# A change to a kernel

A Trainium2 kernel in Tile. Each change is traced through the code before it is run; then its result is given, and at the end why.

## The kernel

This version passes the check below. Parts that the changes do not touch are left out, as marked.

~~~python
from contextlib import ExitStack
import concourse.bass as bass
import concourse.tile as tile
from concourse import mybir
from concourse.masks import make_identity
from concourse._compat import with_exitstack
F32 = mybir.dt.float32
BF16 = mybir.dt.bfloat16
I32 = mybir.dt.int32
U8 = mybir.dt.uint8
U16 = mybir.dt.uint16
AF = mybir.ActivationFunctionType
ALU = mybir.AluOpType
AX = mybir.AxisListType
BIG = 2.0 ** 100
LN_EPS = 1e-5
COS_EPS = 1e-8
THRESHOLD = 0.1
SUM_MAX = 2.0 ** 60
class Weights:
    BLOCKS = ((0, 0), (1, 0), (1, 1), (0, 1))
    def __init__(self, nc, const, a):
        P, D, DH = 128, a["x"].shape[2], 64
        self.nc, self.const, self.a = nc, const, a
        self.ident = const.tile([P, P], F32, name="ident")
        make_identity(nc, self.ident)
        self.gt = const.tile([P, P], F32, name="gt")
# ... lines 28 to 30 left out
        self.gb = const.tile([P, D // P], F32, name="gb")
        nc.scalar.dma_start(out=self.gb, in_=a["gcn_map_b"].rearrange("(c p) -> p c", p=P))
        self.ident_b = const.tile([P, P], BF16, name="ident_b")
        nc.vector.tensor_copy(self.ident_b, self.ident)
        self.below = const.tile([P, 1], F32, name="below")
        nc.vector.memset(self.below, -THRESHOLD)
        self.ones = const.tile([P, DH], F32, name="ones")
        nc.vector.memset(self.ones, 1.0)
        self.blk32 = const.tile([P, 32], F32, name="blk32")
# ... lines 40 to 42 left out
        self.two = const.tile([P, 2, 32], F32, name="two")
# ... lines 44 to 46 left out
        self.wc = const.tile([P, 7, D // P // 2, D // 2], F32, name="wc")
        self.bc = const.tile([P, D], F32, name="bc")
    def load_w(self, key, name):
        ap = self.a[key]
        t = self.const.tile([128, ap.shape[0] // 128, ap.shape[1]], F32, name=name)
        self.nc.sync.dma_start(out=t, in_=ap.rearrange("(c p) f -> p c f", p=128))
        return t
    def load_seven(self, keys, name):
        aps = [self.a[k] for k in (keys if isinstance(keys, tuple) else (keys, keys))]
        half = aps[0].shape[0] // 2
        t = self.const.tile([128, 7, half // 128, half], F32, name=name)
        for n, (i, j) in enumerate(self.BLOCKS):
            f = 0 if isinstance(keys, tuple) else j * half
            block = aps[j][i * half:(i + 1) * half, f:f + half]
            self.nc.sync.dma_start(out=t[:, n], in_=block.rearrange("(c p) f -> p c f", p=128))
        return t
    def finish_seven(self, t):
        sub = self.nc.vector.tensor_sub
        sub(t[:, 5], t[:, 2], t[:, 3])
        sub(t[:, 3], t[:, 3], t[:, 0])
        sub(t[:, 4], t[:, 2], t[:, 3])
        sub(t[:, 6], t[:, 1], t[:, 4])
    def load_b(self, key, name):
        ap = self.a[key]
        t = self.const.tile([128, ap.shape[0] // 128], F32, name=name)
        self.nc.scalar.dma_start(out=t, in_=ap.rearrange("(c p) -> p c", p=128))
        return t
    def load_map(self):
        self.wm, self.bm = self.load_seven("map_wT", "wm"), self.load_b("map_b", "bm")
    def load_scores(self):
        self.wq, self.bq = self.load_seven("q_wT", "wq"), self.load_b("q_b", "bq")
        self.wk, self.bk = self.load_seven("k_wT", "wk"), self.load_b("k_b", "bk")
    def load_rest(self):
        self.wv1 = self.load_w("Wv", "wv1")
        self.wqk1 = self.load_seven(("Wq", "Wk"), "wqk1")
        self.wo1 = self.load_w("Wo", "wo1")
        bo = self.a["bo"]
        self.bo_b = self.const.tile([128, bo.shape[0]], F32, name="bo_b")
        self.nc.sync.dma_start(out=self.bo_b, in_=bass.AP(tensor=bo.tensor, offset=bo.offset,
                                                            ap=[[0, 128], [1, bo.shape[0]]]))
    def load_folded(self, gws):
        gw = self.a["gcn_map_w"].rearrange("(c p) f -> p c f", p=128)
        for k, t in enumerate(gws):
            self.nc.sync.dma_start(out=t, in_=gw[:, 2 * k:2 * k + 2, :])
    def fold(self, gws, bank, put):
        nc, P = self.nc, 128
        NKC = self.gb.shape[1]
        for c in range(NKC):
            p = bank(f"p_wc{c}", [P, NKC * P])
            for k in range(NKC):
                nc.tensor.matmul(p[:, k * P:(k + 1) * P], gws[k // 2][:, k % 2, c * P:(c + 1) * P], self.gt,
                                 start=True, stop=True)
            put(c, p)
    def fold_bias(self, gbb, bank):
        nc, P = self.nc, 128
        NKC = self.gb.shape[1]
        nc.vector.tensor_copy(gbb, self.gb[:, :, None].to_broadcast([P, NKC, P]))
        p = bank("p_bc", [P, NKC * P])
        for k in range(NKC):
            nc.tensor.matmul(p[:, k * P:(k + 1) * P], gbb[:, k, :], self.gt, start=True, stop=True)
        nc.vector.tensor_copy(self.bc, p)
    def put_seven(self, c, p):
        i, k = divmod(c, self.wc.shape[2])
        half = self.wc.shape[3]
        for j in range(2):
            self.nc.scalar.copy(self.wc[:, self.BLOCKS.index((i, j)), k, :], p[:, j * half:(j + 1) * half])
@with_exitstack
def fast_path(ctx, tc, a, w, chk, out):
    nc = tc.nc
    x, adj = a["x"], a["adj"]
    B, S, D = x.shape
    P, DH = 128, 64
    H0, NKC = D // DH, D // P
    INNER = a["Wq"].shape[1]
    H1, NIC = INNER // DH, INNER // P
    NT = S // P
    SCALE = DH ** -0.5
    io = ctx.enter_context(tc.tile_pool(name="io", bufs=4))
    sb2 = ctx.enter_context(tc.tile_pool(name="sb2", bufs=2))
    sb1 = ctx.enter_context(tc.tile_pool(name="sb1", bufs=1))
    small = ctx.enter_context(tc.tile_pool(name="small", bufs=4))
    dram = ctx.enter_context(tc.tile_pool(name="dram", bufs=2, space=bass.MemoryType.DRAM))
    ring = ctx.enter_context(tc.tile_pool(name="ring", bufs=8, space=bass.MemoryType.PSUM))
    x_t = x.rearrange("b (t p) d -> b p t d", p=P)
    adj_t = adj.rearrange("b (t p) c -> b p t c", p=P)
    out_t = out.rearrange("b (t p) d -> b p t d", p=P)
    def bank(name, shape=(P, 2, S), dtype=F32):
        return ring.tile(list(shape), dtype, tag="bank", name=name)
    class Graph:
        pass
    def load(i):
        g = Graph()
        g.i, g.last, g.e, g.d, g.far = i, i == B - 1, {}, {}, {}
        g.xs = io.tile([P, NT, D], F32, tag="xs", name=f"xs{i}")
        nc.sync.dma_start(out=g.xs, in_=x_t[i])
        g.ad = io.tile([P, NT, S], U8, tag="ad", name=f"ad{i}", bufs=3)
        nc.sync.dma_start(out=g.ad, in_=adj_t[i])
        return g
    def moments(g, tag):
        st = small.tile([P, NT, 6], F32, tag="st", name=f"st{tag}")
        g.mv = small.tile([P, NT, 2], F32, tag="mv", name=f"mv{tag}")
        for t in range(NT):
            nc.vector.bn_stats(st[:, t, :], g.xs[:, t, :])
            nc.vector.bn_aggr(g.mv[:, t, :], st[:, t, :])
        g.rs = small.tile([P, NT], F32, tag="rs", name=f"rs{tag}")
        nc.vector.tensor_scalar_add(g.rs, g.mv[:, :, 1], LN_EPS)
    def deviations(g):
        nc.scalar.activation(g.rs, g.rs, AF.Sqrt)
        nc.vector.reciprocal(g.rs, g.rs)
    def normalized(g, tag):
        g.xn = []
        for t in range(NT):
            xn = sb2.tile([P, D], F32, tag="xn", name=f"xn{tag}_{t}")
            nc.vector.tensor_scalar(xn, g.xs[:, t, :], g.mv[:, t, 0:1], g.rs[:, t:t + 1],
                                    op0=ALU.subtract, op1=ALU.mult)
            g.xn.append(xn)
    def turned(g, tag, home):
        hT = sb1.tile([P, NKC, S], F32, tag=home, name=f"hT{tag}")
        for t, xn in enumerate(g.xn):
            p = bank(f"p_t{tag}_{t}", [P, NKC, P])
            for c in range(NKC):
                nc.tensor.transpose(p[:, c, :], xn[:, c * P:(c + 1) * P], w.ident)
            nc.scalar.activation(hT[:, :, t * P:(t + 1) * P], p, AF.Relu)
        return hT
    def shifts(g, tag):
        deviations(g)
        g.shift = small.tile([P, NT], F32, tag="shift", name=f"shift{tag}")
        nc.vector.scalar_tensor_tensor(g.shift, g.mv[:, :, 0], -1.0, g.rs, op0=ALU.mult, op1=ALU.mult)
        g.flat = sb1.tile([P, NT, 2, D], U16, tag="kT", name=f"flat{tag}")
        g.turn = sb1.tile([P, 2, NKC, S], U16, tag="nT", name=f"turn{tag}")
    def sent(g, tag, t):
        xn = sb2.tile([P, D], F32, tag="xn", name=f"xn{tag}_{t}")
        nc.scalar.activation(xn, g.xs[:, t, :], AF.Relu, bias=g.shift[:, t:t + 1], scale=g.rs[:, t:t + 1])
        bits = xn.bitcast(U16).rearrange("p (d k) -> p k d", k=2)
        for k in range(2):
            nc.scalar.copy(g.flat[:, t, k, :], bits[:, k, :])
            nc.sync.dma_start_transpose(out=g.turn[:, k, :, t * P:(t + 1) * P], in_=g.flat[:, t, k, :])
    def joined(g, tag):
        g.hT = sb1.tile([P, NKC, S], F32, tag="hT", name=f"hT{tag}")
        g.bits = g.hT.bitcast(U16).rearrange("p c (q k) -> p k c q", k=2)
    def join(g, k):
        nc.scalar.copy(g.bits[:, k], g.turn[:, k])
    HC = NKC // 2
    def left_factors(src, tag, name):
        a = [src[:, HC * k:HC * (k + 1), t * P:(t + 1) * P] for t in range(2) for k in range(2)]
        ss = sb1.tile([P, 4, HC, P], F32, tag=tag, name=f"{tag}{name}")
        nc.gpsimd.tensor_add(ss[:, 0], a[2], a[3])
        nc.gpsimd.tensor_sub(ss[:, 1], ss[:, 0], a[0])
        nc.gpsimd.tensor_sub(ss[:, 2], a[0], a[2])
        nc.gpsimd.tensor_sub(ss[:, 3], a[1], ss[:, 1])
        return a + [ss[:, k] for k in range(4)]
    def seven_products(left, wt, bias, dst, name, tokens_first=False):
        a11, a12, a21, a22, s1, s2, s3, s4 = left
        opened = set()
        def product(p, region, block, src):
            for c in range(HC):
                if tokens_first:
                    nc.tensor.matmul(region, src[:, c, :], wt[:, block, c, :],
                                     start=p not in opened, stop=True, skip_group_check=True)
                    opened.add(p)
                    continue
                for f in range(HC):
                    nc.tensor.matmul(region[:, f, :], wt[:, block, c, f * P:(f + 1) * P], src[:, c, :],
                                     start=p not in opened, stop=True, skip_group_check=True)
                    opened.add(p)
        shape = [P, HC * P] if tokens_first else [P, HC, P]
        def biased(region, features, what):
            t = sb2.tile(shape, F32, tag=f"u{what}", name=f"u{what}{name}")
            if bias is None:
                nc.scalar.copy(t, region)
                return t
            if tokens_first:
                nc.vector.tensor_add(t, region, bias[:, features * HC * P:(features + 1) * HC * P])
                return t
            for f in range(HC):
                m = HC * features + f
                nc.scalar.activation(t[:, f, :], region[:, f, :], AF.Identity, bias=bias[:, m:m + 1])
            return t
        def out(tokens, features, x, y):
            if tokens_first:
                d = dst[:, tokens, HC * P * features:HC * P * (features + 1)]
            else:
                d = dst[:, HC * features:HC * (features + 1), tokens * P:(tokens + 1) * P]
            nc.vector.tensor_add(d, x, y)
        p24 = bank(f"{name}_24", [P, 2] + shape[1:])
        product("24", p24[:, 0], 1, a12)
        if tokens_first:
            yield
        product("24", p24[:, 1], 6, a22)
        p2 = biased(p24[:, 0], 0, 2)
        p4 = biased(p24[:, 1], 0, 4)
        yield
        pz = bank(f"{name}_z", shape)
        product("z", pz, 0, a11)
        out(0, 0, pz, p2)
        p53 = bank(f"{name}_53", [P, 2] + shape[1:])
        product("53", p53[:, 0], 3, s1)
        product("53", p53[:, 1], 2, s4)
        p5 = biased(p53[:, 0], 1, 5)
        yield
        product("z", pz, 4, s2)
        u4 = sb1.tile(shape, F32, tag="uu", name=f"uu{name}")
        nc.vector.tensor_add(u4, pz, p5)
        out(0, 1, p53[:, 1], u4)
        yield
        product("z", pz, 5, s3)
        out(1, 1, pz, p5)
        out(1, 0, pz, p4)
        yield
    def edges(g):
        adb = sb1.tile([P, NT, S], BF16, tag="adb", name=f"adb{g.i}")
        nc.gpsimd.tensor_scalar(adb, g.ad, -1.0, 1.0, op0=ALU.mult, op1=ALU.add)
        g.keep = small.tile([P, NT], F32, tag="keep", name=f"keep{g.i}")
        nc.gpsimd.tensor_copy(g.keep, adb[:, :, 0])
        g.mask = sb2.tile([P, NT, S], BF16, tag="mask", name=f"mask{g.i}", bufs=3)
        for t in range(NT):
            nc.sync.dma_start_transpose(out=g.mask[:, :, t * P:(t + 1) * P], in_=adb[:, t, :])
    def mapped(g):
        g.mT = sb1.tile([P, NKC, S], F32, tag="mT", name=f"mT{g.i}")
        return seven_products(g.left_h, w.wm, w.bm, g.mT, f"p_m{g.i}")
    def squares(g):
        g.sq = sb1.tile([P, NKC, S], F32, tag="wide", name=f"sq{g.i}")
        for n in range(2):
            c = slice(2 * n, 2 * n + 2)
            nc.scalar.activation(g.sq[:, c, :], g.mT[:, c, :], AF.Square)
    def halved(g):
        g.left_m = left_factors(g.mT, "sm", g.i)
    def messages(g):
        g.sem = sb2.tile([P, NT, D], F32, tag="sem", name=f"sem{g.i}")
        return seven_products(g.left_h, w.wc, w.bc, g.sem, f"p_s{g.i}", tokens_first=True)
    def norms(g):
        p = bank(f"p_n{g.i}", [P, S])
        for c in range(NKC):
            nc.tensor.matmul(p[32 * c:32 * (c + 1), :], w.blk32, g.sq[:, c, :], start=True, stop=True)
        return p
    def lengths(g, p):
        g.rn = sb1.tile([P, S], F32, tag="rn", name=f"rn{g.i}")
        nc.vector.tensor_scalar_max(g.rn, p, COS_EPS * COS_EPS)
    def by_head(rows, step, dst, name):
        n = P // step
        by = dram.tile([n // 2, 2, S], F32, tag=f"by{step}", name=f"by_{name}")
        nc.sync.dma_start(out=by.rearrange("c s q -> (c s) q"), in_=rows[::step, :])
        for s in range(2):
            nc.sync.dma_start(out=dst[s * DH:(s + 1) * DH], in_=by[None, :, s, :].to_broadcast([DH, n // 2, S]))
    def spread(g):
        g.nT = sb1.tile([P, NKC, S], F32, tag="nT", name=f"nT{g.i}")
        by_head(g.rn, 16, g.nT, f"rn{g.i}")
    def units(g):
        nc.vector.tensor_mul(g.nT, g.nT, g.mT)
    def queries(g):
        g.qT = sb1.tile([P, NKC, S], F32, tag="qT", name=f"qT{g.i}")
        return seven_products(g.left_m, w.wq, w.bq, g.qT, f"p_q{g.i}")
    def keys(g):
        g.kT = sb1.tile([P, NKC, S], F32, tag="kT", name=f"kT{g.i}")
        return seven_products(g.left_m, w.wk, w.bk, g.kT, f"p_k{g.i}")
    def products(rows, cols, c, name):
        ps = [bank(f"{name}_{s}", [P, NT, S]) for s in range(2)]
        for j in range(NT):
            for s in range(2):
                h = slice(s * DH, (s + 1) * DH)
                nc.tensor.matmul(ps[s][:, j, :], rows[h, c, j * P:(j + 1) * P], cols[h, c, :], start=True, stop=True)
        return ps
    def exps(ps, name):
        e = sb2.tile([P, 2, NT * S], F32, tag="e", name=f"e{name}", bufs=6)
        for s, p in enumerate(ps):
            nc.scalar.activation(e[:, s, :], p.rearrange("p j q -> p (j q)"), AF.Exp, scale=SCALE)
        return e
    def masked(e, mask, edges):
        m = mask.rearrange("p j q -> p (j q)")[:, None, :].to_broadcast([P, 2, NT * S])
        if edges:
            nc.vector.scalar_tensor_tensor(e, m, 0.5, e, op0=ALU.is_lt, op1=ALU.mult)
        else:
            nc.vector.tensor_mul(e, e, m)
    def halves(e, name):
        d = sb2.tile([P, 2, S], F32, tag="d", name=f"d{name}", bufs=6)
        nc.gpsimd.tensor_add(d, e[:, :, :S], e[:, :, S:])
        return d
    def weighed(av, n, vs, q, h0):
        for j in range(NT):
            for s in range(2):
                nc.tensor.matmul(av[s * DH:(s + 1) * DH, n, :], vs[:, j, (h0 + s) * DH:(h0 + s + 1) * DH],
                                 q[:, s, j * S:(j + 1) * S], start=(j == 0), stop=(j == NT - 1))
    def cosines(g, c):
        ps = [bank(f"co{g.i}_{c}_{s}", [P, NT, S]) for s in range(2)]
        for j in range(NT):
            for s in range(2):
                h = slice(s * DH, (s + 1) * DH)
                nc.tensor.matmul(ps[s][:, j, j * P:], g.nT[h, c, j * P:(j + 1) * P], g.nT[h, c, j * P:],
                                 start=(j == 0), stop=True, skip_group_check=True)
        return ps
    def far_off(g, c, co):
        up = sb2.tile([P, 2, P], BF16, tag="up", name=f"up{g.i}_{c}", bufs=4)
        for s, p in enumerate(co):
            nc.scalar.activation(up[:, s, :], p[:, 0, P:], AF.Relu, bias=w.below)
            for lo, hi in ((0, S), (S + P, 2 * S)):
                e = g.e[c][:, s, lo:hi]
                nc.vector.scalar_tensor_tensor(e, p.rearrange("p j q -> p (j q)")[:, lo:hi], THRESHOLD, e,
                                               op0=ALU.is_gt, op1=ALU.mult)
        g.far[c] = sb2.tile([P, 2, P], BF16, tag="far", name=f"far{g.i}_{c}", bufs=4)
        nc.sync.dma_start_transpose(out=g.far[c], in_=up.rearrange("p s q -> p (s q)"))
    def far_added(g, c):
        if not g.last:
            nc.gpsimd.tensor_add(g.d[c], g.d[c], g.e[c][:, :, :S])
    def far_back(g, c):
        e = g.e[c][:, :, S:S + P]
        nc.vector.scalar_tensor_tensor(e, g.far[c], 0.0, e, op0=ALU.is_gt, op1=ALU.mult)
        if not g.last:
            nc.gpsimd.tensor_add(g.d[c], g.d[c], g.e[c][:, :, S:])
    def values(g, n):
        av = bank(f"av{g.i}_{n}")
        for c in (2 * n, 2 * n + 1):
            weighed(av, c - 2 * n, g.sem, g.e[c], 2 * c)
        nc.scalar.activation(g.avs[:, 2 * n:2 * n + 2, :], av, AF.Relu)
    def sums(g):
        sm = bank(f"sm{g.i}", [P, S])
        for n in range(2):
            for m in range(1 + NT if g.last else 1):
                for k in range(4):
                    c, s = 2 * n + k // 2, k % 2
                    part = g.e[c][:, s, (m - 1) * S:m * S] if m else g.d[c][:, s, :]
                    nc.tensor.matmul(sm[32 * k:32 * (k + 1), :], w.two[:, n, :], part, start=(n == 0 and m == 0),
                                     stop=(n == 1 and m == (NT if g.last else 0)))
        nc.scalar.activation(g.sms, sm, AF.Copy, accum_out=chk[:, g.i, 0:1])
    def sums_back(g):
        rt = bank(f"rt{g.i}", [P, NT, P])
        for t in range(NT):
            nc.tensor.transpose(rt[:, t, :], g.sms[:, t * P:(t + 1) * P], w.ident)
        r = small.tile([P, NT, 2, 4], F32, tag="r", name=f"r{g.i}", bufs=2)
        nc.vector.reciprocal(r, rt.rearrange("p t (k n) -> p t n k", n=32)[:, :, :2, :])
        rc = small.tile([P, NT, 2, 4], F32, tag="rc", name=f"rc{g.i}", bufs=2)
        nc.scalar.activation(rc, r, AF.Copy, accum_out=chk[:, g.i, 1:2])
        g.rk = small.tile([P, NT, H0], F32, tag="rk", name=f"rk{g.i}", bufs=2)
        for t in range(NT):
            nc.vector.tensor_scalar_mul(g.rk[:, t, :], r[:, t].rearrange("p n k -> p (n k)"), g.keep[:, t:t + 1])
    def heads_back(g):
        for t in range(NT):
            p = bank(f"p_l{g.i}_{t}", [P, NKC, P])
            for c in range(NKC):
                nc.tensor.transpose(p[:, c, :], g.avs[:, c, t * P:(t + 1) * P], w.ident)
            o = sb2.tile([P, H0, DH], F32, tag="xn", name=f"o{g.i}_{t}")
            nc.vector.tensor_mul(o, p.rearrange("p c (h d) -> p (c h) d", d=DH),
                                 g.rk[:, t, :, None].to_broadcast([P, H0, DH]))
            nc.gpsimd.tensor_add(g.xs[:, t, :], g.xs[:, t, :], o.rearrange("p h d -> p (h d)"))
    def queries_keys1(g):
        left = left_factors(g.h1T, "sh", f"1_{g.i}")
        qk = sb1.tile([P, 2 * NIC, S], F32, tag="qk1", name=f"qk1_{g.i}")
        g.q1T, g.k1T = qk[:, :NIC, :], qk[:, NIC:, :]
        return seven_products(left, w.wqk1, None, qk, f"p_qk1{g.i}")
    def values_in(g, t):
        if t == 0:
            g.v = sb1.tile([P, NT, INNER], F32, tag="v", name=f"v{g.i}")
            g.p_v = bank(f"p_v{g.i}", [P, NT, INNER])
        for c in range(NKC):
            nc.tensor.matmul(g.p_v[:, t, :], g.h1T[:, c, t * P:(t + 1) * P], w.wv1[:, c, :],
                             start=(c == 0), stop=(c == NKC - 1))
        if t == NT - 1:
            nc.vector.tensor_copy(g.v, g.p_v)
    def values1(b):
        av = bank(f"av1_{b.i}")
        for c in range(NIC):
            weighed(av, c, b.v, b.e1[c], 2 * c)
        nc.scalar.copy(b.avs1, av)
    def sums1(b):
        zb = bank(f"zb{b.i}", [P, S])
        last = NT - 1 if b.last else 0
        for m in range(last + 1):
            for h in range(H1):
                c, s = divmod(h, 2)
                part = b.e1[c][:, s, m * S:(m + 1) * S] if b.last else b.d1[c][:, s, :]
                nc.tensor.matmul(zb[32 * h:32 * (h + 1), :], w.ones[:, :32], part, start=(m == 0), stop=(m == last))
        own = sb1.tile([P, 2, NIC, S], F32, tag="qk1", name=f"own{b.i}")
        b.avs1, b.z = own[:, 0], own[:, 1]
        b.rz = sb1.tile([P, S], F32, tag="rz", name=f"rz{b.i}")
        nc.scalar.activation(b.rz, zb, AF.Copy, accum_out=chk[:, b.i, 2:3])
        nc.vector.reciprocal(b.rz, b.rz)
        by_head(b.rz, 32, b.z, f"rz{b.i}")
    def divided(b):
        nc.vector.tensor_mul(b.avs1, b.avs1, b.z)
    def result(b, t):
        p = bank(f"p_o{b.i}_{t}", [P, D])
        for c in range(NIC):
            nc.tensor.matmul(p, b.avs1[:, c, t * P:(t + 1) * P], w.wo1[:, c, :], start=(c == 0), stop=(c == NIC - 1))
        nc.vector.tensor_add(b.xs[:, t, :], p, b.xs[:, t, :])
    def period(i):
        g = graphs.get(i) if i < B else None
        b, nx, n2 = graphs.get(i - 1), graphs.get(i + 1), graphs.get(i + 2)
        def off_edges(*cs):
            for c in cs if g else ():
                masked(g.e[c], g.mask, edges=False)
        def halved_sums(*cs):
            for c in cs if g else ():
                g.d[c] = halves(g.e[c], f"0_{i}_{c}")
        if b:
            b.e1 = [exps(products(b.k1T, b.q1T, c, f"sc1_{b.i}_{c}"), f"1_{b.i}_{c}") for c in range(NIC)]
        if g:
            for c in range(NKC):
                g.e[c] = exps(products(g.kT, g.qT, c, f"sc0_{i}_{c}"), f"0_{i}_{c}")
        if b:
            for c in range(NIC):
                masked(b.e1[c], b.mask, edges=True)
            if b.last:
                for t in range(NT):
                    values_in(b, t)
        if nx:
            m, s = mapped(nx), messages(nx)
            next(m)
            next(s)
        off_edges(0, 1)
        halved_sums(1, 0)
        if b and not b.last:
            b.d1 = [halves(b.e1[c], f"1_{b.i}_{c}") for c in range(NIC)]
        if g:
            units(g)
        if nx:
            next(m)
        off_edges(2)
        halved_sums(2)
        if nx:
            next(m)
            next(s)
            next(m)
            halved(nx)
        if g:
            for c in range(NKC):
                far_off(g, c, cosines(g, c))
                if c == 0:
                    off_edges(3)
                    halved_sums(3)
            for c in range(NKC):
                far_added(g, c)
        if n2:
            shifts(n2, f"0_{n2.i}")
        if nx:
            q = queries(nx)
            next(q)
            next(s)
        if n2:
            sent(n2, f"0_{n2.i}", 0)
        if nx:
            next(q)
            squares(nx)
            next(s)
        if n2:
            sent(n2, f"0_{n2.i}", 1)
        for c in range(NKC):
            if nx and c < 3:
                next((q, s, q)[c])
            if g:
                far_back(g, c)
        if nx:
            lengths(nx, norms(nx))
        if i == 0:
            w.finish_seven(w.wqk1)
        if b:
            sums1(b)
            values1(b)
        if g:
            g.avs = sb1.tile([P, NKC, S], F32, tag="wide", name=f"avs{i}")
            g.sms = sb1.tile([P, S], F32, tag="sms", name=f"sms{i}")
            values(g, 0)
            values(g, 1)
            sums(g)
        if n2:
            joined(n2, f"0_{n2.i}")
            join(n2, 0)
        if nx:
            k = keys(nx)
            next(k)
        if b:
            nc.scalar.activation(b.rz, b.rz, AF.Copy, accum_out=chk[:, b.i, 3:4])
        if g:
            sums_back(g)
            heads_back(g)
        if n2:
            join(n2, 1)
        if nx:
            next(k)
        if n2:
            edges(n2)
        if b:
            divided(b)
        if g:
            moments(g, f"1_{i}")
        if nx:
            next(k)
        if g:
            deviations(g)
        if g:
            normalized(g, f"1_{i}")
        if nx:
            nc.scalar.activation(nx.rn, nx.rn, AF.Sqrt)
        nc.scalar.activation(spare[:, 1:], spare[:, :1], AF.Exp)
        if b:
            for t in range(NT):
                result(b, t)
                if b.last:
                    nc.sync.dma_start(out=out_t[b.i][:, t], in_=b.xs[:, t])
            if not b.last:
                nc.sync.dma_start(out=out_t[b.i], in_=b.xs)
        if i + 3 < B:
            graphs[i + 3] = load(i + 3)
        if g:
            g.h1T = turned(g, f"1_{i}", "wide")
            j = queries_keys1(g)
            for t in range(NT):
                nc.gpsimd.tensor_add(g.xs[:, t, :], g.xs[:, t, :], w.bo_b)
        if nx:
            next(k)
        if g:
            next(j)
        if nx:
            nc.vector.reciprocal(nx.rn, nx.rn)
            spread(nx)
        if g:
            next(j)
        if g:
            next(j)
            if not g.last:
                values_in(g, 0)
            next(j)
        if n2:
            n2.left_h = left_factors(n2.hT, "sh", n2.i)
        if i + 3 < B:
            moments(graphs[i + 3], f"0_{i + 3}")
        if g and not g.last:
            values_in(g, 1)
    def normal_input(g):
        g.hT = turned(g, f"0_{g.i}", "hT")
        g.left_h = left_factors(g.hT, "sh", g.i)
    with tc.manual_schedule():
        spare = small.tile([P, 2], F32, tag="spare", name="spare", bufs=1)
        nc.vector.memset(spare, 0.0)
        graphs = {0: load(0)}
        w.load_map()
        gws = [sb2.tile([P, 2, D], F32, tag="e", name=f"gw{k}", bufs=6) for k in range(2)]
        w.load_folded(gws)
        w.load_scores()
        graphs.update({n: load(n) for n in range(1, min(3, B))})
        w.load_rest()
        def normal(n):
            moments(graphs[n], f"0_{n}")
            deviations(graphs[n])
            normalized(graphs[n], f"0_{n}")
        g = graphs[0]
        normal(0)
        normal_input(g)
        edges(g)
        w.finish_seven(w.wm)
        m = mapped(g)
        next(m)
        next(m)
        w.fold(gws, bank, w.put_seven)
        next(m)
        w.finish_seven(w.wq)
        next(m)
        halved(g)
        squares(g)
        w.finish_seven(w.wk)
        q, k, s = queries(g), keys(g), messages(g)
        next(q)
        lengths(g, norms(g))
        w.fold_bias(sb2.tile([P, NKC, P], F32, tag="xn", name="gbb"), bank)
        w.finish_seven(w.wc)
        for step in (k, q, k, q, k, q, k):
            next(step)
        nc.scalar.activation(g.rn, g.rn, AF.Sqrt)
        nc.vector.reciprocal(g.rn, g.rn)
        spread(g)
        if B > 1:
            edges(graphs[1])
            normal(1)
        nc.scalar.activation(spare[:, 1:], spare[:, :1], AF.Exp)
        for _ in range(5):
            next(s)
        if B > 1:
            normal_input(graphs[1])
        if B > 2:
            moments(graphs[2], "0_2")
        for i in range(B + 1):
            period(i)
@with_exitstack
def general_path(ctx, tc, a, w, out):
    nc = tc.nc
    x, adj = a["x"], a["adj"]
    B, S, D = x.shape
    P, DH = 128, 64
    H0, NKC = D // DH, D // P
    INNER = a["Wq"].shape[1]
    H1, NIC = INNER // DH, INNER // P
    NT = S // P
    SCALE = DH ** -0.5
    one = ctx.enter_context(tc.tile_pool(name="gone", bufs=1))
    wq = one.tile([P, NKC, D], F32, tag="gwq", name="gwq")
    nc.sync.dma_start(out=wq, in_=a["q_wT"].rearrange("(c p) f -> p c f", p=P))
    wm = one.tile([P, NKC, D], F32, tag="gwm", name="gwm")
    nc.sync.dma_start(out=wm, in_=a["map_wT"].rearrange("(c p) f -> p c f", p=P))
    wc = one.tile([P, NKC, D], F32, tag="gwc", name="gwc")
    gws = [one.tile([P, 2, D], F32, tag=f"ggw{k}", name=f"ggw{k}") for k in range(2)]
    w.load_folded(gws)
    wk = one.tile([P, NKC, D], F32, tag="gwk", name="gwk")
    nc.sync.dma_start(out=wk, in_=a["k_wT"].rearrange("(c p) f -> p c f", p=P))
    wq1, wk1 = (one.tile([P, NKC, INNER], F32, tag=f"g{k}", name=f"g{k}") for k in ("Wq", "Wk"))
    for t, k in ((wq1, "Wq"), (wk1, "Wk")):
        nc.sync.dma_start(out=t, in_=a[k].rearrange("(c p) f -> p c f", p=P))
    two = ctx.enter_context(tc.tile_pool(name="gtwo", bufs=2))
    small = ctx.enter_context(tc.tile_pool(name="gsmall", bufs=4))
    ps2 = ctx.enter_context(tc.tile_pool(name="gps2", bufs=2, space=bass.MemoryType.PSUM))
    ps1 = ctx.enter_context(tc.tile_pool(name="gps1", bufs=4, space=bass.MemoryType.PSUM))
    blk = one.tile([P, P], F32, tag="gblk", name="gblk")
# ... lines 656 to 659 left out
    adj_t = adj.rearrange("b (t p) c -> p (b t) c", p=P)
    out_t = out.rearrange("b (t p) d -> p (b t) d", p=P)
    def bank(name, shape):
        return ps1.tile(shape, F32, tag="gbank", name=name)
    def norm_relu_T(xs, tag):
        hT = one.tile([P, NKC, S], F32, tag="ghT", name=f"ghT{tag}")
        for t in range(NT):
            st = small.tile([P, 6], F32, tag="gst", name=f"gst{tag}_{t}")
            mv = small.tile([P, 2], F32, tag="gmv", name=f"gmv{tag}_{t}")
            rs = small.tile([P, 1], F32, tag="grs", name=f"grs{tag}_{t}")
            nc.vector.bn_stats(st, xs[:, t, :])
            nc.vector.bn_aggr(mv, st)
            nc.vector.tensor_scalar_add(rs, mv[:, 1:2], LN_EPS)
            nc.scalar.activation(rs, rs, AF.Sqrt)
            nc.vector.reciprocal(rs, rs)
            xn = two.tile([P, D], F32, tag="gxn", name=f"gxn{tag}_{t}")
            nc.vector.tensor_scalar(xn, xs[:, t, :], mv[:, 0:1], rs, op0=ALU.subtract, op1=ALU.mult)
            p = bank(f"gp_t{tag}_{t}", [P, NKC, P])
            for c in range(NKC):
                nc.tensor.transpose(p[:, c, :], xn[:, c * P:(c + 1) * P], w.ident)
            nc.scalar.activation(hT[:, :, t * P:(t + 1) * P], p, AF.Relu)
        return hT
    def features_first(wt, src, m, name):
        p = bank(name, [P, S])
        nk = wt.shape[1]
        for c in range(nk):
            nc.tensor.matmul(p, wt[:, c, m * P:(m + 1) * P], src[:, c, :], start=(c == 0), stop=(c == nk - 1))
        return p
    def tokens_first(wt, src, t, name):
        nk, width = wt.shape[1], wt.shape[2]
        p = bank(name, [P, width])
        for c in range(nk):
            nc.tensor.matmul(p, src[:, c, t * P:(t + 1) * P], wt[:, c, :], start=(c == 0), stop=(c == nk - 1))
        return p
    def exp_scores(neg, qT, kT, t, c0, name, sums=None):
        sc = ps2.tile([P, 2, 2, S], F32, tag="gsc", name=f"gsc{name}")
# ... lines 696 to 702 left out
        mx = small.tile([P, 2, 2], F32, tag="gmx", name=f"gmx{name}")
        nc.vector.tensor_reduce(mx, sc, AX.X, ALU.max)
        nc.vector.tensor_scalar_mul(mx, mx, -SCALE)
        e = two.tile([P, 2, 2, S], F32, tag="ge", name=f"ge{name}")
# ... lines 707 to 712 left out
    def mix(e, v, h0, name):
        eT = two.tile([P, 2, 2, NT, P], F32, tag="geT", name=f"geT{name}")
# ... lines 715 to 720 left out
        av = bank(f"gp_av{name}", [P, 4, DH + 1])
# ... lines 722 to 729 left out
    with tc.For_i(0, B) as b:
        xs = one.tile([P, NT, D], F32, tag="gxs", name="gxs")
        nc.sync.dma_start(out=xs, in_=x_t[:, bass.ds(b * NT, NT), :])
        ad = one.tile([P, NT, S], U8, tag="gad", name="gad")
        nc.sync.dma_start(out=ad, in_=adj_t[:, bass.ds(b * NT, NT), :])
        neg0 = one.tile([P, NT, S], BF16, tag="gneg0", name="gneg0")
        nc.gpsimd.tensor_scalar(neg0, ad, -BIG, 0.0, op0=ALU.mult, op1=ALU.add)
        neg1 = one.tile([P, NT, S], BF16, tag="gneg1", name="gneg1")
        nc.gpsimd.tensor_scalar(neg1, ad, -1.0, BIG, op0=ALU.add, op1=ALU.mult)
        keep = one.tile([P, NT], F32, tag="gkeep", name="gkeep")
        nc.gpsimd.tensor_scalar(keep, ad[:, :, 0], -1.0, 1.0, op0=ALU.mult, op1=ALU.add)
        hT = norm_relu_T(xs, "0")
        mT = one.tile([P, NKC, S], F32, tag="gmT", name="gmT")
        nT = one.tile([P, NKC, S], F32, tag="gnT", name="gnT")
# ... lines 744 to 746 left out
        sem = one.tile([P, NT, H0, DH + 1], F32, tag="gsem", name="gsem")
# ... lines 748 to 752 left out
        for m in range(NKC):
            sq = two.tile([P, S], F32, tag="gsq", name=f"gsq{m}")
# ... lines 755 to 757 left out
            rn = two.tile([P, S], F32, tag="grn", name=f"grn{m}")
# ... lines 759 to 762 left out
        qT = one.tile([P, NKC, S], F32, tag="gqT", name="gqT")
        kT = one.tile([P, NKC, S], F32, tag="gkT", name="gkT")
# ... lines 765 to 769 left out
        for t in range(NT):
            for g in range(H0 // 4):
                name = f"0_{t}_{g}"
                zs = small.tile([P, 4], F32, tag="gzs", name=f"gzs{name}")
                e = exp_scores(neg0, qT, kT, t, 2 * g, name, sums=zs)
                co = ps2.tile([P, 2, 2, S], F32, tag="gsc", name=f"gco{name}")
# ... lines 776 to 782 left out
                r = small.tile([P, 4], F32, tag="gr", name=f"gr{name}")
# ... lines 784 to 786 left out
                o = two.tile([P, 4, DH], F32, tag="go", name=f"go{name}")
# ... lines 788 to 794 left out
        q1T = one.tile([P, NIC, S], F32, tag="gq1T", name="gq1T")
        k1T = one.tile([P, NIC, S], F32, tag="gk1T", name="gk1T")
# ... lines 797 to 799 left out
        v = one.tile([P, NT, H1, DH + 1], F32, tag="gv", name="gv")
# ... lines 801 to 804 left out
        for t in range(NT):
# ... lines 806 to 808 left out
            r = small.tile([P, 4], F32, tag="gr", name=f"gr{name}")
            nc.vector.reciprocal(r, av[:, :, DH])
            o = two.tile([P, 4, DH], F32, tag="go", name=f"go{name}")
# ... lines 812 to 816 left out
            oT = two.tile([P, NIC, P], F32, tag="goT", name=f"goT{name}")
# ... lines 818 to 821 left out
            y = two.tile([P, D], F32, tag="gy", name=f"gy{name}")
# ... lines 823 to 845 left out
):
# ... lines 847 to 849 left out
    P = 128
    const = ctx.enter_context(tc.tile_pool(name="const", bufs=1))
    w = Weights(nc, const, a)
    B = x.shape[0]
    chk = const.tile([P, B, 4], F32, name="chk")
    nc.vector.memset(chk, 0.0)
    fast_path(tc, a, w, chk, out)
    bad = const.tile([1, 1], I32, name="bad")
    with tc.tile_pool(name="fps", bufs=1, space=bass.MemoryType.PSUM) as psum:
        nc.vector.tensor_single_scalar(chk, chk, SUM_MAX, op=ALU.is_le)
        ok = const.tile([P, 1], F32, name="ok")
        nc.vector.tensor_reduce(ok, chk, AX.XY, ALU.min)
        p = psum.tile([1, P], F32, name="p_ok")
        nc.tensor.transpose(p, ok, w.ident)
        low = const.tile([1, 1], F32, name="low")
# ... lines 865 to 868 left out
_INS = ["x", "adj", "L0_gnn_map_w", "L0_gnn_map_b", "L0_gnn_q_w", "L0_gnn_q_b", "L0_gnn_k_w", "L0_gnn_k_b",
        "L0_gnn_gcn_map_w", "L0_gnn_gcn_map_b", "L0_gnn_gcn_W", "L1_gnn_Wq", "L1_gnn_Wk", "L1_gnn_Wv",
        "L1_gnn_Wo", "L1_gnn_bo"]
_TRANSPOSED = {"L0_gnn_map_w", "L0_gnn_q_w", "L0_gnn_k_w", "L0_gnn_gcn_W"}
def kernel(**inputs):
# ... lines 874 to 880 left out
    for name in _INS:
# ... lines 882 to 884 left out
        args.append(nc.dram_tensor(f"in_{name}_dram", a.shape, _mybir.dt.from_np(a.dtype), kind="ExternalInput").ap())
    o = nc.dram_tensor("out_0_dram", inputs["x"].shape, _mybir.dt.float32, kind="ExternalOutput").ap()
# ... lines 887 to 891 left out
~~~

## The check

Each version is built for the chip and then run in the instruction-level simulator with its race detector on. The run must end, and the outputs must be finite and agree with the reference within bounds. A version can fail by a data race, a semaphore race, a deadlock, NaN or inf, wrong values, a read of memory that it has not written, or a refusal by the build. The simulator fills memory that was never written with NaN and refuses most reads of bytes that still belong to an earlier tile. Tile gives a tile its slot at its first write; tiles of one tag take their slots in the order in which the code first writes them, while other ready work may be reordered; a deadlock over slots is found when the kernel is built.

## Change 1, to the kernel above

~~~diff
--- before.py
+++ after.py
@@ -136,7 +136,7 @@
         pass
     def load(i):
         g = Graph()
-        g.i, g.last, g.e, g.d, g.far = i, i == B - 1, {}, {}, {}
+        g.i, g.e, g.d, g.far = i, {}, {}, {}
         g.xs = io.tile([P, NT, D], F32, tag="xs", name=f"xs{i}")
         nc.sync.dma_start(out=g.xs, in_=x_t[i])
         g.ad = io.tile([P, NT, S], U8, tag="ad", name=f"ad{i}", bufs=3)
@@ -344,29 +344,31 @@
                                                op0=ALU.is_gt, op1=ALU.mult)
         g.far[c] = sb2.tile([P, 2, P], BF16, tag="far", name=f"far{g.i}_{c}", bufs=4)
         nc.sync.dma_start_transpose(out=g.far[c], in_=up.rearrange("p s q -> p (s q)"))
-    def far_added(g, c):
-        if not g.last:
-            nc.gpsimd.tensor_add(g.d[c], g.d[c], g.e[c][:, :, :S])
+    def far_added(g, c, half):
+        nc.gpsimd.tensor_add(g.d[c], g.d[c], g.e[c][:, :, half * S:(half + 1) * S])
     def far_back(g, c):
         e = g.e[c][:, :, S:S + P]
         nc.vector.scalar_tensor_tensor(e, g.far[c], 0.0, e, op0=ALU.is_gt, op1=ALU.mult)
-        if not g.last:
-            nc.gpsimd.tensor_add(g.d[c], g.d[c], g.e[c][:, :, S:])
     def values(g, n):
         av = bank(f"av{g.i}_{n}")
         for c in (2 * n, 2 * n + 1):
             weighed(av, c - 2 * n, g.sem, g.e[c], 2 * c)
         nc.scalar.activation(g.avs[:, 2 * n:2 * n + 2, :], av, AF.Relu)
-    def sums(g):
-        sm = bank(f"sm{g.i}", [P, S])
-        for n in range(2):
-            for m in range(1 + NT if g.last else 1):
-                for k in range(4):
-                    c, s = 2 * n + k // 2, k % 2
-                    part = g.e[c][:, s, (m - 1) * S:m * S] if m else g.d[c][:, s, :]
-                    nc.tensor.matmul(sm[32 * k:32 * (k + 1), :], w.two[:, n, :], part, start=(n == 0 and m == 0),
-                                     stop=(n == 1 and m == (NT if g.last else 0)))
+    def sums(g, parts, name):
+        sm = bank(f"{name}{g.i}", [P, S])
+        for c in range(NKC):
+            ps = parts(c)
+            for j, part in enumerate(ps):
+                for s in range(2):
+                    n, k = divmod(2 * c + s, 4)
+                    nc.tensor.matmul(sm[32 * k:32 * (k + 1), :], w.two[:, n, :], part[:, s, :],
+                                     start=(n == 0 and j == 0), stop=(n == 1 and j == len(ps) - 1))
+        return sm
+    def total(g, sm):
+        g.sms = sb1.tile([P, S], F32, tag="sms", name=f"sms{g.i}")
         nc.scalar.activation(g.sms, sm, AF.Copy, accum_out=chk[:, g.i, 0:1])
+    def both(e):
+        return [e[:, :, m * S:(m + 1) * S] for m in range(NT)]
     def sums_back(g):
         rt = bank(f"rt{g.i}", [P, NT, P])
         for t in range(NT):
@@ -392,32 +394,33 @@
         qk = sb1.tile([P, 2 * NIC, S], F32, tag="qk1", name=f"qk1_{g.i}")
         g.q1T, g.k1T = qk[:, :NIC, :], qk[:, NIC:, :]
         return seven_products(left, w.wqk1, None, qk, f"p_qk1{g.i}")
-    def values_in(g, t):
-        if t == 0:
+    def values_in(g, t, cs=range(NKC)):
+        if t == 0 and cs[0] == 0:
             g.v = sb1.tile([P, NT, INNER], F32, tag="v", name=f"v{g.i}")
             g.p_v = bank(f"p_v{g.i}", [P, NT, INNER])
-        for c in range(NKC):
+        for c in cs:
             nc.tensor.matmul(g.p_v[:, t, :], g.h1T[:, c, t * P:(t + 1) * P], w.wv1[:, c, :],
                              start=(c == 0), stop=(c == NKC - 1))
-        if t == NT - 1:
-            nc.vector.tensor_copy(g.v, g.p_v)
     def values1(b):
         av = bank(f"av1_{b.i}")
         for c in range(NIC):
             weighed(av, c, b.v, b.e1[c], 2 * c)
-        nc.scalar.copy(b.avs1, av)
-    def sums1(b):
-        zb = bank(f"zb{b.i}", [P, S])
-        last = NT - 1 if b.last else 0
-        for m in range(last + 1):
-            for h in range(H1):
-                c, s = divmod(h, 2)
-                part = b.e1[c][:, s, m * S:(m + 1) * S] if b.last else b.d1[c][:, s, :]
-                nc.tensor.matmul(zb[32 * h:32 * (h + 1), :], w.ones[:, :32], part, start=(m == 0), stop=(m == last))
+        return av
+    def own(b):
         own = sb1.tile([P, 2, NIC, S], F32, tag="qk1", name=f"own{b.i}")
         b.avs1, b.z = own[:, 0], own[:, 1]
+    def sums1(b, parts):
+        zb = bank(f"zb{b.i}", [P, S])
+        for c in range(NIC):
+            ps = parts(c)
+            for j, part in enumerate(ps):
+                for s in range(2):
+                    h = 2 * c + s
+                    nc.tensor.matmul(zb[32 * h:32 * (h + 1), :], w.ones[:, :32], part[:, s, :],
+                                     start=(j == 0), stop=(j == len(ps) - 1))
         b.rz = sb1.tile([P, S], F32, tag="rz", name=f"rz{b.i}")
         nc.scalar.activation(b.rz, zb, AF.Copy, accum_out=chk[:, b.i, 2:3])
+    def inverted(b):
         nc.vector.reciprocal(b.rz, b.rz)
         by_head(b.rz, 32, b.z, f"rz{b.i}")
     def divided(b):
@@ -428,148 +431,193 @@
             nc.tensor.matmul(p, b.avs1[:, c, t * P:(t + 1) * P], w.wo1[:, c, :], start=(c == 0), stop=(c == NIC - 1))
         nc.vector.tensor_add(b.xs[:, t, :], p, b.xs[:, t, :])
     def period(i):
-        g = graphs.get(i) if i < B else None
-        b, nx, n2 = graphs.get(i - 1), graphs.get(i + 1), graphs.get(i + 2)
+        g, nx = graphs[i], graphs[i + 1]
+        b, n2 = graphs.get(i - 1), graphs.get(i + 2)
         def off_edges(*cs):
-            for c in cs if g else ():
+            for c in cs:
                 masked(g.e[c], g.mask, edges=False)
         def halved_sums(*cs):
-            for c in cs if g else ():
+            for c in cs:
                 g.d[c] = halves(g.e[c], f"0_{i}_{c}")
         if b:
             b.e1 = [exps(products(b.k1T, b.q1T, c, f"sc1_{b.i}_{c}"), f"1_{b.i}_{c}") for c in range(NIC)]
-        if g:
-            for c in range(NKC):
-                g.e[c] = exps(products(g.kT, g.qT, c, f"sc0_{i}_{c}"), f"0_{i}_{c}")
+        for c in range(NKC):
+            g.e[c] = exps(products(g.kT, g.qT, c, f"sc0_{i}_{c}"), f"0_{i}_{c}")
         if b:
             for c in range(NIC):
                 masked(b.e1[c], b.mask, edges=True)
-            if b.last:
-                for t in range(NT):
-                    values_in(b, t)
-        if nx:
-            m, s = mapped(nx), messages(nx)
-            next(m)
-            next(s)
+        m, s = mapped(nx), messages(nx)
+        next(m)
+        next(s)
         off_edges(0, 1)
         halved_sums(1, 0)
-        if b and not b.last:
+        if b:
             b.d1 = [halves(b.e1[c], f"1_{b.i}_{c}") for c in range(NIC)]
-        if g:
-            units(g)
-        if nx:
-            next(m)
+        units(g)
+        next(m)
         off_edges(2)
         halved_sums(2)
-        if nx:
-            next(m)
-            next(s)
-            next(m)
-            halved(nx)
-        if g:
-            for c in range(NKC):
-                far_off(g, c, cosines(g, c))
-                if c == 0:
-                    off_edges(3)
-                    halved_sums(3)
-            for c in range(NKC):
-                far_added(g, c)
+        next(m)
+        next(s)
+        next(m)
+        halved(nx)
+        for c in range(NKC):
+            far_off(g, c, cosines(g, c))
+            if c == 0:
+                off_edges(3)
+                halved_sums(3)
+        for c in range(NKC):
+            far_added(g, c, 0)
         if n2:
             shifts(n2, f"0_{n2.i}")
-        if nx:
-            q = queries(nx)
-            next(q)
-            next(s)
+        q = queries(nx)
+        next(q)
+        next(s)
         if n2:
             sent(n2, f"0_{n2.i}", 0)
-        if nx:
-            next(q)
-            squares(nx)
-            next(s)
+        next(q)
+        squares(nx)
+        next(s)
         if n2:
             sent(n2, f"0_{n2.i}", 1)
         for c in range(NKC):
-            if nx and c < 3:
+            if c < 3:
                 next((q, s, q)[c])
-            if g:
-                far_back(g, c)
-        if nx:
-            lengths(nx, norms(nx))
+            far_back(g, c)
+            far_added(g, c, 1)
+        lengths(nx, norms(nx))
         if i == 0:
             w.finish_seven(w.wqk1)
         if b:
-            sums1(b)
-            values1(b)
-        if g:
-            g.avs = sb1.tile([P, NKC, S], F32, tag="wide", name=f"avs{i}")
-            g.sms = sb1.tile([P, S], F32, tag="sms", name=f"sms{i}")
-            values(g, 0)
-            values(g, 1)
-            sums(g)
+            sums1(b, lambda c: [b.d1[c]])
+            own(b)
+            inverted(b)
+            nc.scalar.copy(b.avs1, values1(b))
+        g.avs = sb1.tile([P, NKC, S], F32, tag="wide", name=f"avs{i}")
+        values(g, 0)
+        values(g, 1)
+        total(g, sums(g, lambda c: [g.d[c]], "sm"))
         if n2:
             joined(n2, f"0_{n2.i}")
             join(n2, 0)
-        if nx:
-            k = keys(nx)
-            next(k)
+        k = keys(nx)
+        next(k)
         if b:
             nc.scalar.activation(b.rz, b.rz, AF.Copy, accum_out=chk[:, b.i, 3:4])
-        if g:
-            sums_back(g)
-            heads_back(g)
+        sums_back(g)
+        heads_back(g)
         if n2:
             join(n2, 1)
-        if nx:
-            next(k)
+        next(k)
         if n2:
             edges(n2)
         if b:
             divided(b)
-        if g:
-            moments(g, f"1_{i}")
-        if nx:
-            next(k)
-        if g:
-            deviations(g)
-        if g:
-            normalized(g, f"1_{i}")
-        if nx:
-            nc.scalar.activation(nx.rn, nx.rn, AF.Sqrt)
+        moments(g, f"1_{i}")
+        next(k)
+        deviations(g)
+        normalized(g, f"1_{i}")
+        nc.scalar.activation(nx.rn, nx.rn, AF.Sqrt)
         nc.scalar.activation(spare[:, 1:], spare[:, :1], AF.Exp)
         if b:
             for t in range(NT):
                 result(b, t)
-                if b.last:
-                    nc.sync.dma_start(out=out_t[b.i][:, t], in_=b.xs[:, t])
-            if not b.last:
-                nc.sync.dma_start(out=out_t[b.i], in_=b.xs)
+            nc.sync.dma_start(out=out_t[b.i], in_=b.xs)
         if i + 3 < B:
             graphs[i + 3] = load(i + 3)
-        if g:
-            g.h1T = turned(g, f"1_{i}", "wide")
-            j = queries_keys1(g)
-            for t in range(NT):
-                nc.gpsimd.tensor_add(g.xs[:, t, :], g.xs[:, t, :], w.bo_b)
-        if nx:
-            next(k)
-        if g:
-            next(j)
-        if nx:
-            nc.vector.reciprocal(nx.rn, nx.rn)
-            spread(nx)
-        if g:
-            next(j)
-        if g:
-            next(j)
-            if not g.last:
-                values_in(g, 0)
-            next(j)
+        g.h1T = turned(g, f"1_{i}", "wide")
+        j = queries_keys1(g)
+        for t in range(NT):
+            nc.gpsimd.tensor_add(g.xs[:, t, :], g.xs[:, t, :], w.bo_b)
+        next(k)
+        next(j)
+        nc.vector.reciprocal(nx.rn, nx.rn)
+        spread(nx)
+        next(j)
+        next(j)
+        values_in(g, 0)
+        next(j)
         if n2:
             n2.left_h = left_factors(n2.hT, "sh", n2.i)
         if i + 3 < B:
             moments(graphs[i + 3], f"0_{i + 3}")
-        if g and not g.last:
-            values_in(g, 1)
+        values_in(g, 1)
+        nc.vector.tensor_copy(g.v, g.p_v)
+    def closing():
+        g, b = graphs[B - 1], graphs.get(B - 2)
+        for c in range(NKC):
+            g.e[c] = exps(products(g.kT, g.qT, c, f"sc0_{g.i}_{c}"), f"0_{g.i}_{c}")
+        units(g)
+        co = [cosines(g, c) for c in range(2)]
+        for c in range(NKC):
+            masked(g.e[c], g.mask, edges=False)
+        first = sb1.tile([P, S], F32, tag="rn", name="first")
+        nc.scalar.activation(first, sums(g, lambda c: both(g.e[c]), "se"), AF.Copy, accum_out=chk[:, g.i, 0:1])
+        for c in range(NKC):
+            far_off(g, c, co[c] if c < 2 else cosines(g, c))
+        if b:
+            b.e1 = [exps(products(b.k1T, b.q1T, c, f"sc1_{b.i}_{c}"), f"1_{b.i}_{c}") for c in range(NIC)]
+        for c in range(NKC):
+            far_back(g, c)
+        if b:
+            for c in range(NIC):
+                masked(b.e1[c], b.mask, edges=True)
+        g.avs = sb1.tile([P, NKC, S], F32, tag="wide", name=f"avs{g.i}")
+        values(g, 0)
+        values(g, 1)
+        g.sms = sb1.tile([P, S], F32, tag="sms", name=f"sms{g.i}")
+        nc.vector.tensor_add(g.sms, sums(g, lambda c: both(g.e[c]), "sm"), first)
+        sums_back(g)
+        heads_back(g)
+        if b:
+            sums1(b, lambda c: both(b.e1[c]))
+            own(b)
+            nc.scalar.copy(b.avs1, values1(b))
+        moments(g, f"1_{g.i}")
+        deviations(g)
+        normalized(g, f"1_{g.i}")
+        nc.scalar.activation(spare[:, 1:], spare[:, :1], AF.Exp)
+        if b:
+            inverted(b)
+            nc.scalar.activation(b.rz, b.rz, AF.Copy, accum_out=chk[:, b.i, 3:4])
+        g.h1T = turned(g, f"1_{g.i}", "wide")
+        j = queries_keys1(g)
+        for t in range(NT):
+            nc.gpsimd.tensor_add(g.xs[:, t, :], g.xs[:, t, :], w.bo_b)
+        next(j)
+        next(j)
+        next(j)
+        values_in(g, 0, (0, 1))
+        next(j)
+        values_in(g, 0, (2, 3))
+        g.e1 = [exps(products(g.k1T, g.q1T, c, f"sc1_{g.i}_{c}"), f"1_{g.i}_{c}") for c in range(NIC)]
+        values_in(g, 1)
+        nc.scalar.copy(g.v, g.p_v)
+        if b:
+            divided(b)
+            result(b, 0)
+        for c in range(NIC):
+            masked(g.e1[c], g.mask, edges=True)
+        z = bank("z")
+        for c in range(NIC):
+            for j, part in enumerate(both(g.e1[c])):
+                for s in range(2):
+                    nc.tensor.matmul(z[s * DH:(s + 1) * DH, c, :], w.ones, part[:, s, :], start=(j == 0),
+                                     stop=(j == NT - 1))
+        spent = sb2.tile([P, NIC, S], F32, tag="xn", name="spent")
+        nc.scalar.activation(spent, z, AF.Copy, accum_out=chk[:, g.i, 2:3])
+        av = values1(g)
+        own(g)
+        if b:
+            result(b, 1)
+            nc.sync.dma_start(out=out_t[b.i], in_=b.xs)
+        for t in range(NT):
+            q = slice(t * P, (t + 1) * P)
+            nc.vector.reciprocal(g.z[:, :, q], z[:, :, q])
+            nc.vector.tensor_mul(g.avs1[:, :, q], av[:, :, q], g.z[:, :, q])
+            result(g, t)
+            nc.sync.dma_start(out=out_t[g.i][:, t], in_=g.xs[:, t])
+        nc.scalar.activation(spent, g.z, AF.Copy, accum_out=chk[:, g.i, 3:4])
     def normal_input(g):
         g.hT = turned(g, f"0_{g.i}", "hT")
         g.left_h = left_factors(g.hT, "sh", g.i)
@@ -622,8 +670,9 @@
             normal_input(graphs[1])
         if B > 2:
             moments(graphs[2], "0_2")
-        for i in range(B + 1):
+        for i in range(B - 1):
             period(i)
+        closing()
 @with_exitstack
 def general_path(ctx, tc, a, w, out):
     nc = tc.nc
~~~

### Trace

1. The diff, in order.
- `load`: drops `g.last`.
- `far_added(g, c, half)`: one gpsimd add per half, tag "d".
- `far_back`: loses its gpsimd add.
- `sums(g, parts, name)`: one "bank" tile, loops c, part, s; returns it. `total`: allocates "sms", accumulates into `chk[:, g.i, 0:1]`. `both`: two slices of S columns.
- `values_in`: takes `cs`; the copy to `g.v` moves to callers. `values1`: returns its bank.
- `own(b)`: allocates the `qk1` tile holding `avs1` and `z`. `sums1` and `inverted`: split apart.
- `period`: loses its None cases and the tail; called for i = 0..B-2.
- `closing()`: new; handles graph B-1 with B-2 as `b`. Touches tags rn, wide, sms, qk1, xn, e, up, far, v, bank, among others.

2. Names and indices. In `period(i)` with i ≤ B-2, is `graphs[i + 1]` always present? Graphs 0..2 load before the loop, and graph i+3 loads in period i, so i+1 ≤ B-1 exists. No printed use of `g.last` survives the diff. Inside `own`, the local `own` shadows only itself. Closed.

3. `sums` index mapping. c=0: 2c+s = 0,1 gives n=0, k=0,1. c=1: n=0, k=2,3. c=2: n=1, k=0,1. c=3: n=1, k=2,3. Each quadrant `sm[32 * k:32 * (k + 1), :]` opens at n=0, j=0 and stops at n=1 with the last part. Could one quadrant's start clear another's group? The Trainium skill's PSUM page says the clear covers the bank times the quadrants written, and each k is its own quadrant. Closed. `two` is filled on left-out lines, but its use with n is as before.

4. Denominator in `closing`. The old last graph summed `g.d[c]` (halves of masked e) plus both halves of the far-masked e. The new code reads `both(g.e[c])` after `masked` and before `far_off` into `first`, then again after `far_back`, then `nc.vector.tensor_add(g.sms, sums(...), first)`. These are the same terms. The add has one PSUM input and one SBUF input, which is legal for VectorE. `first` uses tag "rn"; its earlier tile `g.rn` was last read by the DMA of `spread` in the preceding period. Closed.

5. `values_in` in parts. `values_in(g, 0, (0, 1))`: cs[0]=0 allocates `g.v` and `g.p_v`; c=0 starts. `values_in(g, 0, (2, 3))`: cs[0]=2 allocates nothing; c=3 stops. Then t=1 starts in the same bank: bits clear, data of t=0 stays. Nothing else writes that bank between. Closed by `if t == 0 and cs[0] == 0`.

6. The ring of eight banks in `closing`. Number the scores 0..7, the two early cosines 8..11, "se" 12, cosines 2 and 3 at 13..16. Tile 16 comes eight after 8, which `far_off` of c=0 reads earlier in code. At the end, take `p_v` as v; the four banks of `sc1` for g are v+1..v+4, `p_o` of b,0 is v+5, `z` v+6, `av` v+7, `p_o` of b,1 v+8. `p_v` is copied before v+8. The ring itself closes.

7. Tag "e", six slots: four g.e and two b.e1 fill it; `g.e1` needs two slots again. All reads of g.e and b.e1 are earlier in the code. Closed.

8. Tag "qk1" in pool `sb1`, `bufs=1`. Holders in `closing`, with b present: first `qk1_{b}`, last read by `products(b.k1T, b.q1T, ...)` early on. Then `own(b)`, first written by `nc.scalar.copy(b.avs1, values1(b))`. Then `queries_keys1(g)` makes `qk1_{g}`, first written by `out(0, 0, pz, p2)`, a `nc.vector.tensor_add` in the second `next(j)`.
Question: is `own(b)` finished by then? Its later accessors are `divided(b)` (reads `avs1` and `z`), `result(b, 0)` and `result(b, 1)`. All stand after the four `next(j)`, after `g.e1 = [exps(products(g.k1T, g.q1T, ...` and, for `result(b, 1)`, after `values1(g)`. So no.

9. Follow that. The vector add that first writes `qk1_{g}` waits for the sole slot, held by `own(b)` until PE has run `result(b, 1)`. In code order PE must first run `products(g.k1T, g.q1T, ...)`, which read `qk1_{g}`. VectorE likewise has `divided(b)` behind that add. Each waits on the other.
In the old code the order was `divided(b)`, `result(b, t)`, then `queries_keys1(g)`, and the new `period` keeps it; only `closing` inverts it.

10. Could reordering of ready work save it? The whole section is under `tc.manual_schedule()`. Even with reordering, `divided(b)` could move up, but `result(b, 0)` needs a "bank" tile, and tiles of one tag are first written in code order. Its tile comes after the four `sc1` banks of g, whose first writes are matmuls reading `qk1_{g}`. `result(b, 1)` comes also after `z`, whose matmuls read `g.e1`. The cycle remains: `qk1_{g}` write, `sc1` of g, `p_o` of b, release of `own(b)`, `qk1_{g}` write.
Does another slot exist? Neither `sb1.tile(... tag="qk1" ...)` call passes `bufs`, so the pool's 1 holds. Not closed.

11. Condition: `b = graphs.get(B - 2)` must exist, so B ≥ 2. B is not printed; four `xs` buffers, and the loads of graph i+3, point to more than one batch. With B = 1 the `own(b)` tile would never be made.

12. Remaining places, briefly. `own(g)` takes "qk1" after g's products have read it. `z` closes c=0 before c=1 starts in the bank. `spent` [P, 2, 256] F32 is 2 KiB, the size of the other "xn" tiles. `nc.vector.reciprocal(g.z[:, :, q], z[:, :, q])` and the product with `av` each take one PSUM input. `far_added(g, c, 1)` follows `far_back(g, c)`, as the deleted lines did.

13. Weighing: the arithmetic and bank groups hold. The one fault is the order over the single "qk1" slot, certain on every schedule when B ≥ 2, and met while the kernel is being built. The forecast is a deadlock over slots.

Verdict before the run: it deadlocks (chance of passing: 4 in 100).

### Result

The version deadlocked.

~~~text
DeadlockException: Deadlock detected!
Tile qk1_63_36243 (needed by I-36264, InstTensorTensor from kernel.py::230) is waiting for a slot of tag 'qk1' of pool 'sb1' (bufs=1); all of that tag's slots are held by own62_36193.
If the tiles on a line above must be live at the same time, raise bufs= for their tag or give some of them another tag.
  line 936, in kernel: with _tile.TileContext(nc) as tc:
~~~

## Trying a fix

Steps 8 to 10 found this: `qk1_63` waits at I-36264, the vector add at line 230, for the only `qk1` slot, held by `own62`. A repair must hold `own62` elsewhere; tag "hT" is idle in `closing` and needs no new space.

~~~diff
--- before.py
+++ after.py
@@ -407,6 +407,6 @@
             weighed(av, c, b.v, b.e1[c], 2 * c)
         return av
-    def own(b):
-        own = sb1.tile([P, 2, NIC, S], F32, tag="qk1", name=f"own{b.i}")
+    def own(b, tag="qk1"):
+        own = sb1.tile([P, 2, NIC, S], F32, tag=tag, name=f"own{b.i}")
         b.avs1, b.z = own[:, 0], own[:, 1]
     def sums1(b, parts):
@@ -572,5 +572,5 @@
         if b:
             sums1(b, lambda c: both(b.e1[c]))
-            own(b)
+            own(b, "hT")
             nc.scalar.copy(b.avs1, values1(b))
         moments(g, f"1_{g.i}")
~~~

`own62` now takes the slot of `hT63`, whose last readers, `mapped` and `messages`, finish in the preceding period. `qk1_63` then waits only for the early score products of graph 62. With D = 512 and S = INNER = 256, both tiles take 4 KiB per partition, so no space is added. `own63` stays on `qk1` after its products. The ring, `e`, `xn` and `wide` close in code order; a fault the deadlock hid, in values or a race, is the remaining risk. Chance of passing: 88 in 100.

The patched version passed the check.

The run confirms that moving `own62` off `qk1` cures the deadlock for the check; the patched version was not run on a chip. The patch adds no wait for a live tile, because the tile that the try calls `hT63`, named `hT0_63` by `joined`, has no reader left in `closing`, and it gives up no part of the change. The try's "A repair must hold `own62` elsewhere" is too strict: a second slot for `qk1`, where space allows, or `divided(b)` and both `result(b, t)` placed before `queries_keys1(g)`, would also break this cycle, the latter by giving up the new order. Another place to mend is `w.finish_seven(w.wqk1)`: with B = 1 no `period` runs, so nothing calls it. This run had a `b` and did not test that.

## Why change 1 failed

Tiles of one tag that are live together need a slot each, and a tile keeps its slot until its last accessor has run. Here the next tile's readers also stand before that accessor. The rule comes from the code and the build's message. Before the change `divided(b)` and `result(b, t)` preceded `queries_keys1(g)`, in the last graph's period as in every other, and that order protected the single slot.

On a chip. The build stops while the instructions are being ordered, so no program exists and nothing reaches a chip.

The trace in hindsight. Steps 8 to 10 decided it, and they hold on the tag, the holder and the waiting add. Step 8 is false in "Its later accessors are `divided(b)` (reads `avs1` and `z`), `result(b, 0)` and `result(b, 1)`": `inverted(b)` also writes `b.z` by DMA, before `queries_keys1(g)`, and `divided(b)` writes `avs1`; the conclusion stands. Step 13 is false in "The one fault": with B = 1 `w.finish_seven(w.wqk1)` is never called, though `closing` still multiplies by the blocks that it fills. The patched version leaves that gap, which cannot matter where a `b` exists. Step 11's doubt is settled: the message's tile names show that a `b` was present. The step 6 bank numbers recount correctly. The failing version never ran the bank claims of steps 3 and 5, but the patched version keeps those lines and passed. Step 1 is too broad in "loses its None cases": `if b:` and `if n2:` stay in `period`, which does not touch the verdict.

To carry over. When a tail is rewritten so that an earlier graph's last steps come after a later graph's first ones, list for each tag the next tile's first write and the tile whose slot it takes, which with `bufs=1` is the one just before it. Check that no access of the earlier tile, read or write, depends on that first write through data, through an engine's order or through the slot order of another tag. An earlier tile whose accesses all stand before that write in the code meets this.
